# Removing the full barrier between the second and third phases: fine-grained waits, earlier small loads, a rotated PSUM ring and a deferred last tail

A Trainium2 kernel in raw Bass, reviewed for correctness before it was run.

## The reference

~~~python
import numpy as np
import jax
import jax.numpy as jnp
def _softmax(x, axis=-1):
    return jax.nn.softmax(x, axis=axis)
def _gelu(x):
    return jax.nn.gelu(x, approximate=True)
def _silu(x):
    return jax.nn.silu(x)
def _sigmoid(x):
    return jax.nn.sigmoid(x)
def _layernorm(x, axis=-1, eps=1e-05):
    m = jnp.mean(x, axis=axis, keepdims=True)
    v = jnp.var(x, axis=axis, keepdims=True)
    return (x - m) / jnp.sqrt(v + eps)
def _scatter_add(tgt, idx, src, axis=0):
    return tgt.at[idx].add(src)
def _segment_sum(src, seg, n):
    return jax.ops.segment_sum(src, seg, n)
kernel_name = 'mk_flamingo_gated_d2_seqx_r4_c6ae40'
def setup_inputs(seed: int=0):
    np.random.seed(seed)
    _w = jnp.asarray
    def _rec_inputs():
        import jax
        import jax.numpy as jnp
        _rk = jax.random.key(seed)
        x = -0.0002928 + 1 * jax.random.normal(jax.random.fold_in(_rk, 1), (16, 128, 512), jnp.float32)
        _lenS = 128 - jax.random.randint(jax.random.fold_in(_rk, 7), (16,), 0, max(1, 128 // 4) + 1, jnp.int32)
        _lenS2 = 128 - jax.random.randint(jax.random.fold_in(_rk, 8), (16,), 0, max(1, 128 // 4) + 1, jnp.int32)
        _ctx_512P = jax.random.normal(jax.random.fold_in(_rk, 11), (16, 16, 128), jnp.float32)
        _ctx_512c = jax.random.dirichlet(jax.random.fold_in(_rk, 511), 0.3 * jnp.ones((16,), jnp.float32), (16, 128))
        _ctx_512t = jnp.einsum('bsk,bkd->bsd', _ctx_512c, _ctx_512P)
        _ctx_512t = _ctx_512t * jax.lax.rsqrt(jnp.mean(jnp.square(_ctx_512t)) + 1e-12) * 0.953939
        ctx_512 = 0.000227908 + 0.99994 * (_ctx_512t + 0.3 * jax.random.normal(jax.random.fold_in(_rk, 611), (16, 128, 128), jnp.float32))
        _g = jax.random.normal(jax.random.fold_in(_rk, 9001), (2, 2), jnp.float32)
        _g = jnp.sign(_g) * jnp.maximum(jnp.abs(_g), 1.0) + (_g == 0) * 1.0
        g_xattn = _g[0]
        g_ffn = _g[1]
        return (x, ctx_512, g_xattn, g_ffn)
    x, ctx_512, g_xattn, g_ffn = _rec_inputs()
    def _L0_xattn_setup():
        import jax, jax.numpy as jnp
        import numpy as np
        B, S, L = (2, 256, 256)
        DIM_Q, H, K, D_C, D_CQ, R = (512, 16, 128, 128, 384, 64)
        def _rope_tables(seq_len, dim, dtype):
            inv_freq = 1.0 / 10000.0 ** (jnp.arange(0, dim, 2, dtype=dtype) / dim)
            t = jnp.arange(seq_len, dtype=dtype)
            freqs = t[:, None] * inv_freq[None, :]
            sin = jnp.repeat(jnp.sin(freqs), 2, axis=-1)
            cos = jnp.repeat(jnp.cos(freqs), 2, axis=-1)
            return (sin, cos)
        def _rotate_half(x):
            h = x.shape[-1] // 2
            return jnp.concatenate([-x[..., h:], x[..., :h]], axis=-1)
        key = jax.random.key(seed)
        ks = jax.random.split(key, 8)
        s_in = 1.0 / np.sqrt(DIM_Q)
        s_k = 1.0 / np.sqrt(K)
        s_cq = 1.0 / np.sqrt(D_CQ)
        s_c = 1.0 / np.sqrt(D_C)
        return {'hidden_q': jax.random.normal(ks[0], (B, S, DIM_Q), jnp.float32), 'kv_c': jax.random.normal(ks[1], (B, L, D_C), jnp.float32), 'Wq': jax.random.normal(ks[2], (H * K, DIM_Q), jnp.float32) * s_in, 'w_kc_q': jax.random.normal(ks[3], (H, K, D_CQ), jnp.float32) * s_k, 'w_kc_kv': jax.random.normal(ks[4], (H, K, D_C), jnp.float32) * s_k, 'W_qr': jax.random.normal(ks[5], (H, D_CQ, R), jnp.float32) * s_cq / np.sqrt(R), 'W_kr': jax.random.normal(ks[6], (H, D_C, R), jnp.float32) * s_c, 'Wo': jax.random.normal(ks[7], (DIM_Q, H * K), jnp.float32) * s_k}
    _L0_xattn_all = _L0_xattn_setup()
    _L0_xattn_in = {k: v for k, v in _L0_xattn_all.items() if k in ('Wq', 'w_kc_q', 'w_kc_kv', 'W_qr', 'W_kr', 'Wo')}
    del _L0_xattn_all
    def _L0_ffn_setup():
        import jax, jax.numpy as jnp
        import numpy as np
        E = 8
        K = 2
        D = 512
        F = 2048
        R = 16
        SCALING = 32.0 / 16.0
        def gelu_new(x):
            return jax.nn.gelu(x, approximate=True)
        key = jax.random.key(seed)
        ks = jax.random.split(key, 9)
        std = 0.02
        hidden_states = jax.random.normal(ks[0], (1, 256, D), dtype=jnp.float32)
        Wr = jax.random.normal(ks[1], (D, E), dtype=jnp.float32) * std
        br = jnp.zeros((E,), dtype=jnp.float32)
        W1 = jax.random.normal(ks[2], (D, F), dtype=jnp.float32) * std
        b1 = jnp.zeros((F,), dtype=jnp.float32)
        W2 = jax.random.normal(ks[3], (F, D), dtype=jnp.float32) * std
        b2 = jnp.zeros((D,), dtype=jnp.float32)
        A1 = jax.random.normal(ks[4], (E, R, D), dtype=jnp.float32) * std
        B1 = jax.random.normal(ks[5], (E, F, R), dtype=jnp.float32) * std
        A2 = jax.random.normal(ks[6], (E, R, F), dtype=jnp.float32) * std
        B2 = jax.random.normal(ks[7], (E, D, R), dtype=jnp.float32) * std
        return {'hidden_states': hidden_states, 'Wr': Wr, 'br': br, 'W1': W1, 'b1': b1, 'W2': W2, 'b2': b2, 'A1': A1, 'B1': B1, 'A2': A2, 'B2': B2}
    _L0_ffn_all = _L0_ffn_setup()
    _L0_ffn_in = {k: v for k, v in _L0_ffn_all.items() if k in ('Wr', 'br', 'W1', 'b1', 'W2', 'b2', 'A1', 'B1', 'A2', 'B2')}
    del _L0_ffn_all
    def _L1_xattn_setup():
        import jax, jax.numpy as jnp
        import numpy as np
        B, S, H, NH, L = (2, 512, 512, 16, 128)
        HD = H // NH
        key = jax.random.key(seed)
        k1, k2, k3, k4, k5 = jax.random.split(key, 5)
        scale = 0.02
        return {'q': jax.random.normal(k1, (B, S, H), dtype=jnp.float32), 'latent_kv': jax.random.normal(k2, (B, S, L), dtype=jnp.float32), 'Wq': jax.random.normal(k3, (H, H), dtype=jnp.float32) * scale, 'Wkv_expand': jax.random.normal(k4, (2 * H, L), dtype=jnp.float32) * scale, 'Wout': jax.random.normal(k5, (H, H), dtype=jnp.float32) * scale}
    _L1_xattn_all = _L1_xattn_setup()
    _L1_xattn_in = {k: v for k, v in _L1_xattn_all.items() if k in ('Wq', 'Wkv_expand', 'Wout')}
    del _L1_xattn_all
    def _L1_ffn_setup():
        import jax, jax.numpy as jnp
        import numpy as np
        B, S, D, K, R = (4, 512, 512, 8, 64)
        key = jax.random.key(seed)
        ks = jax.random.split(key, 7)
        x = jax.random.normal(ks[0], (B, S, D), dtype=jnp.float32)
        U = jax.random.normal(ks[1], (K, D, R), dtype=jnp.float32) * 0.02
        V = jax.random.normal(ks[2], (K, R, D), dtype=jnp.float32) * 0.02
        W1 = jax.random.normal(ks[3], (D, D), dtype=jnp.float32) * 0.02
        b1 = jnp.zeros((D,), dtype=jnp.float32)
        W2 = jax.random.normal(ks[4], (D, K), dtype=jnp.float32) * 0.02
        b2 = jnp.zeros((K,), dtype=jnp.float32)
        return {'x': x, 'U': U, 'V': V, 'W1': W1, 'b1': b1, 'W2': W2, 'b2': b2}
    _L1_ffn_all = _L1_ffn_setup()
    _L1_ffn_in = {k: v for k, v in _L1_ffn_all.items() if k in ('U', 'V', 'W1', 'b1', 'W2', 'b2')}
    del _L1_ffn_all
    return {'x': x, 'ctx_512': ctx_512, 'g_xattn': g_xattn, 'g_ffn': g_ffn, 'L0_xattn_Wq': _L0_xattn_in['Wq'], 'L0_xattn_w_kc_q': _L0_xattn_in['w_kc_q'], 'L0_xattn_w_kc_kv': _L0_xattn_in['w_kc_kv'], 'L0_xattn_W_qr': _L0_xattn_in['W_qr'], 'L0_xattn_W_kr': _L0_xattn_in['W_kr'], 'L0_xattn_Wo': _L0_xattn_in['Wo'], 'L0_ffn_Wr': _L0_ffn_in['Wr'], 'L0_ffn_br': _L0_ffn_in['br'], 'L0_ffn_W1': _L0_ffn_in['W1'], 'L0_ffn_b1': _L0_ffn_in['b1'], 'L0_ffn_W2': _L0_ffn_in['W2'], 'L0_ffn_b2': _L0_ffn_in['b2'], 'L0_ffn_A1': _L0_ffn_in['A1'], 'L0_ffn_B1': _L0_ffn_in['B1'], 'L0_ffn_A2': _L0_ffn_in['A2'], 'L0_ffn_B2': _L0_ffn_in['B2'], 'L1_xattn_Wq': _L1_xattn_in['Wq'], 'L1_xattn_Wkv_expand': _L1_xattn_in['Wkv_expand'], 'L1_xattn_Wout': _L1_xattn_in['Wout'], 'L1_ffn_U': _L1_ffn_in['U'], 'L1_ffn_V': _L1_ffn_in['V'], 'L1_ffn_W1': _L1_ffn_in['W1'], 'L1_ffn_b1': _L1_ffn_in['b1'], 'L1_ffn_W2': _L1_ffn_in['W2'], 'L1_ffn_b2': _L1_ffn_in['b2']}
def reference(x, ctx_512, g_xattn, g_ffn, L0_xattn_Wq, L0_xattn_w_kc_q, L0_xattn_w_kc_kv, L0_xattn_W_qr, L0_xattn_W_kr, L0_xattn_Wo, L0_ffn_Wr, L0_ffn_br, L0_ffn_W1, L0_ffn_b1, L0_ffn_W2, L0_ffn_b2, L0_ffn_A1, L0_ffn_B1, L0_ffn_A2, L0_ffn_B2, L1_xattn_Wq, L1_xattn_Wkv_expand, L1_xattn_Wout, L1_ffn_U, L1_ffn_V, L1_ffn_W1, L1_ffn_b1, L1_ffn_W2, L1_ffn_b2):
    import jax
    import jax.numpy as jnp
    def _L0_xattn_ref(hidden_q, kv_c, Wq, w_kc_q, w_kc_kv, W_qr, W_kr, Wo):
        import jax, jax.numpy as jnp
        import numpy as np
        B, S, L = (2, 256, 256)
        DIM_Q, H, K, D_C, D_CQ, R = (512, 16, 128, 128, 384, 64)
        def _rope_tables(seq_len, dim, dtype):
            inv_freq = 1.0 / 10000.0 ** (jnp.arange(0, dim, 2, dtype=dtype) / dim)
            t = jnp.arange(seq_len, dtype=dtype)
            freqs = t[:, None] * inv_freq[None, :]
            sin = jnp.repeat(jnp.sin(freqs), 2, axis=-1)
            cos = jnp.repeat(jnp.cos(freqs), 2, axis=-1)
            return (sin, cos)
        def _rotate_half(x):
            h = x.shape[-1] // 2
            return jnp.concatenate([-x[..., h:], x[..., :h]], axis=-1)
        b, s, _ = hidden_q.shape
        l = kv_c.shape[1]
        q_hk = (hidden_q @ Wq.T).reshape(b, s, H, K)
        q_big = jnp.einsum('bshk,hkq->bshq', q_hk, w_kc_q)
        sin, cos = _rope_tables(l, D_C, kv_c.dtype)
        kv_rope = kv_c * cos[None] + _rotate_half(kv_c) * sin[None]
        q_r = jnp.einsum('bshq,hqr->bhsr', q_big, W_qr)
        k_r = jnp.einsum('bld,hdr->bhlr', kv_rope, W_kr)
        scores = jnp.einsum('bhsr,bhlr->bhsl', q_r, k_r)
        attn = jax.nn.softmax(scores, axis=-1)
        ctx_c = jnp.einsum('bhsl,bld->bhsd', attn, kv_rope)
        ctx_lat = jnp.einsum('bhsd,hkd->bshk', ctx_c, w_kc_kv)
        out = ctx_lat.reshape(b, s, H * K) @ Wo.T
        return out
    def _L0_ffn_ref(hidden_states, Wr, br, W1, b1, W2, b2, A1, B1, A2, B2):
        import jax, jax.numpy as jnp
        import numpy as np
        E = 8
        K = 2
        D = 512
        F = 2048
        R = 16
        SCALING = 32.0 / 16.0
        def gelu_new(x):
            return jax.nn.gelu(x, approximate=True)
        B, S, Dm = hidden_states.shape
        x = hidden_states.reshape(-1, Dm)
        probs = jax.nn.softmax(x @ Wr + br, axis=-1)
        w, idx = jax.lax.top_k(probs, K)
        combine = jnp.einsum('tk,tke->te', w, jax.nn.one_hot(idx, E, dtype=x.dtype))
        base_h1 = x @ W1 + b1
        t1 = jnp.einsum('td,erd->ter', x, A1)
        l1 = jnp.einsum('ter,efr->tef', t1, B1) * SCALING
        a = gelu_new(base_h1[:, None, :] + l1)
        ca = a * combine[:, :, None]
        mix = ca.sum(axis=1)
        t2 = jnp.einsum('tef,erf->ter', ca, A2)
        l2 = jnp.einsum('ter,edr->td', t2, B2) * SCALING
        out = mix @ W2 + combine.sum(-1, keepdims=True) * b2 + l2
        return out.reshape(B, S, Dm)
    def _L1_xattn_ref(q, latent_kv, Wq, Wkv_expand, Wout):
        import jax, jax.numpy as jnp
        import numpy as np
        B, S, H, NH, L = (2, 512, 512, 16, 128)
        HD = H // NH
        b, sq, _ = q.shape
        sk = latent_kv.shape[1]
        qp = q @ Wq.T
        kv = latent_kv @ Wkv_expand.T
        k, v = jnp.split(kv, 2, axis=-1)
        qh = qp.reshape(b, sq, NH, HD).transpose(0, 2, 1, 3)
        kh = k.reshape(b, sk, NH, HD).transpose(0, 2, 1, 3)
        vh = v.reshape(b, sk, NH, HD).transpose(0, 2, 1, 3)
        inv_sqrt_d = 1.0 / jnp.sqrt(jnp.float32(HD))
        scores = jnp.einsum('bhqd,bhkd->bhqk', qh, kh) * inv_sqrt_d
        causal = jnp.tril(jnp.ones((sq, sk), dtype=bool))
        scores = jnp.where(causal, scores, jnp.finfo(scores.dtype).min)
        attn = jax.nn.softmax(scores, axis=-1)
        out = jnp.einsum('bhqk,bhkd->bhqd', attn, vh)
        out = out.transpose(0, 2, 1, 3).reshape(b, sq, H)
        return out @ Wout.T
    def _L1_ffn_ref(x, U, V, W1, b1, W2, b2):
        import jax, jax.numpy as jnp
        import numpy as np
        B, S, D, K, R = (4, 512, 512, 8, 64)
        h = jax.nn.relu(jnp.einsum('bsd,de->bse', x, W1) + b1)
        alpha = jax.nn.softmax(jnp.einsum('bse,ek->bsk', h, W2) + b2, axis=-1)
        vx = jnp.einsum('krd,bsd->bskr', V, x)
        uvx = jnp.einsum('kdr,bskr->bskd', U, vx)
        out = jnp.einsum('bsk,bskd->bsd', alpha, uvx)
        return out
    x = x + jnp.tanh(g_xattn[0]) * _L0_xattn_ref(_layernorm(x, axis=-1), ctx_512, L0_xattn_Wq, L0_xattn_w_kc_q, L0_xattn_w_kc_kv, L0_xattn_W_qr, L0_xattn_W_kr, L0_xattn_Wo)
    x = x + jnp.tanh(g_ffn[0]) * _L0_ffn_ref(_layernorm(x, axis=-1), L0_ffn_Wr, L0_ffn_br, L0_ffn_W1, L0_ffn_b1, L0_ffn_W2, L0_ffn_b2, L0_ffn_A1, L0_ffn_B1, L0_ffn_A2, L0_ffn_B2)
    x = x + jnp.tanh(g_xattn[1]) * _L1_xattn_ref(_layernorm(x, axis=-1), ctx_512, L1_xattn_Wq, L1_xattn_Wkv_expand, L1_xattn_Wout)
    x = x + jnp.tanh(g_ffn[1]) * _L1_ffn_ref(_layernorm(x, axis=-1), L1_ffn_U, L1_ffn_V, L1_ffn_W1, L1_ffn_b1, L1_ffn_W2, L1_ffn_b2)
    return x
_drawn_inputs = setup_inputs
def setup_inputs(seed=0):
    import zlib
    import numpy as np
    out = dict(_drawn_inputs(seed))
    spreads = {'g_ffn': (-1.0, 0.6),
     'L0_ffn_br': (0.0, 0.8),
     'L0_ffn_b1': (0.0, 0.8),
     'L0_ffn_b2': (0.0, 2.0),
     'L1_ffn_b1': (0.0, 2.0),
     'L1_ffn_b2': (0.0, 2.0)}
    factors = {'L0_ffn_Wr': 6.497,
     'L0_ffn_A1': 8.0,
     'L0_ffn_B1': 8.0,
     'L0_ffn_A2': 8.0,
     'L0_ffn_B2': 8.0,
     'L1_xattn_Wq': 64.0,
     'L1_ffn_U': 4.455,
     'L1_ffn_V': 4.486,
     'L1_ffn_W1': 8.0,
     'L1_ffn_W2': 8.0,
     'L1_xattn_Wkv_expand': 8.0,
     'L1_xattn_Wout': 8.0}
    for name, (base, spread) in spreads.items():
        noise = np.random.default_rng([zlib.crc32(name.encode()), seed]).standard_normal(out[name].shape)
        drawn = base * np.exp(spread * noise) if base else spread * noise
        out[name] = jnp.asarray(drawn.astype(out[name].dtype))
    for name, factor in factors.items():
        out[name] = (out[name] * factor).astype(out[name].dtype)
    return out
~~~

## The kernel before

This version passed the check below.

Parts that the change does not touch are left out, as marked.

~~~python
from contextlib import ExitStack
import numpy as np
import concourse.bass as bass
from concourse import mybir
ALU = mybir.AluOpType
ACT = mybir.ActivationFunctionType
AX = mybir.AxisListType.X
F32 = mybir.dt.float32
FR = mybir.dt.float32r
BF16 = mybir.dt.bfloat16
U32 = mybir.dt.uint32
NT = 2048
D = 512
NM = 4
EPS = 1e-5
NDS = 24
class Op:
    def __init__(self, eng, fn, waits):
        self.eng, self.fn, self.waits = eng, fn, waits
        self.marked = False
        self.sem = self.val = None
class Queue:
    def __init__(self, sem):
        self.sem, self.ops, self.held = sem, [], []
    def wait(self, *ops):
        self.held += flat(ops)
    def do(self, fn, *waits):
# ... lines 28 to 74 left out
def flat(ops):
# ... lines 76 to 82 left out
            out.append(o)
    return out
class Buf:
    def __init__(self, ap):
        self.ap, self.free = ap, []
class Ring:
    def __init__(self, bufs):
        self.bufs, self.n = bufs, 0
    def take(self):
        b = self.bufs[self.n % len(self.bufs)]
        self.n += 1
        return b
def build(nc, i, out):
    ctx = ExitStack()
    with ctx:
        def sem(name):
            return ctx.enter_context(nc.semaphore(name))
        def sb(name, shape, dt, st=None):
            return (st or ctx).enter_context(nc.sbuf_tensor(name, shape, dt))
        PE, DVE, AC, PL = (Queue(sem(n)) for n in ("s_pe", "s_dve", "s_act", "s_pool"))
        SP = DmaQueue([sem(f"s_dma{k}") for k in range(NDS)])
        bank = [Buf(ctx.enter_context(nc.psum_tensor(f"bank{k}", [128, 512], F32))) for k in range(8)]
        AR = sb("AR", [128, 32768], FR)
        XT0 = sb("XT0", [128, 4096], FR)
        STG = sb("STG", [128, 3456], F32)
        XR = sb("XR", [128, 5, 512], F32)
        ident = sb("ident", [128, 128], F32)
        g4 = sb("g4", [128, 4], F32)
        tg = sb("tg", [128, 4], F32)
        mhalf = sb("mhalf", [128, 4], F32)
        st6 = sb("st6", [128, 4, 6], F32)
        mv = sb("mv", [128, 2, 4, 2], F32)
        ve = sb("ve", [128, 2, 4], F32)
        rstd = sb("rstd", [128, 2, 4], F32)
        st12 = ExitStack()
        MSK = sb("MSK", [128, 2, 512], F32)
        rt = sb("rt", [128, 4, 8], F32)
        m8 = sb("m8", [128, 4, 8], F32)
        ix = sb("ix", [128, 4, 8], U32)
        ixf = rt
        MM = sb("MM", [128, 4, 24], F32)
        mA, mB, mR = MM[:, :, 0:8], MM[:, :, 8:16], MM[:, :, 16:24]
        brb = sb("brb", [128, 8], F32)
        io8 = sb("io8", [128, 8], F32)
        b1c = sb("b1c", [128, 16], F32)
        sc = sb("sc", [128, 4, 4], F32)
        w1c = sb("w1c", [128, 2, 4], F32)
        w12c = sb("w12c", [128, 2, 4], F32)
        TM = sb("TM", [128, 4, 512], FR, st12)
        WAB = sb("WAB", [128, 2112], FR, st12)
        SEL = sb("SEL", [128, 4, 128], FR, st12)
        with ExitStack() as st1:
            PT = sb("PT", [128, 2048], FR, st1)
            Pb = sb("Pb", [128, 1024], F32, st1)
            CT = sb("CT", [128, 2048], FR, st1)
            cs = sb("cs", [128, 2, 128], F32, st1)
            Msb = sb("Msb", [128, 128], F32, st1)
            sm = sb("sm", [128, 4, 8], F32, st1)
            sb("gap", [128, 608], F32, st1)
            Q = sb("Q", [128, 512], F32, st1)
            K = sb("K", [128, 512], F32, st1)
            kvr = sb("kvr", [128, 4, 128], F32, st1)
        AH = sb("AH", [128, 6144], FR, st12)
        BA = sb("BA", [128, 3, 4, 128], FR, st12)
        WAh, WAl, B2h, B2l = WAB[:, 0:544], WAB[:, 544:1088], WAB[:, 1088:1600], WAB[:, 1600:2112]
        scr = [nc.dram_tensor(f"scr{k}", [NT, D], F32, kind="Internal").ap() for k in range(3)]
        xs = [i["x"], scr[0], scr[1], scr[2], out]
        stored = [[None] * 16 for _ in range(5)]
        xr = Ring([Buf(XR[:, k, :]) for k in range(5)])
        slots = [Buf(STG[:, 512 * k:512 * k + 512]) for k in range(6)]
        def load(dst, src, *waits):
            return SP.do(lambda e: e.dma_start(dst, src), *waits)
        def mm(o, w, x, start, stop, *waits):
            return PE.do(lambda e: e.matmul(o, w, x, start=start, stop=stop, skip_group_check=True), *waits)
        def mm3(o, w, x, start, stop, *waits):
            mm(o, w[1], x[0], start, False, *waits)
            mm(o, w[0], x[1], False, False)
            return mm(o, w[0], x[0], False, stop)
        def tr(o, x, *waits):
            return PE.do(lambda e: e.transpose(o, x, ident[:, :]), *waits)
        def act(o, x, func, *waits, **kw):
            return AC.do(lambda e: e.activation(o, x, func, **kw), *waits)
# ... lines 165 to 169 left out
            return q.do(lambda e: e.tensor_scalar(out=o, in0=a, scalar1=s1, scalar2=s2, op0=op0, op1=op1), *waits)
        def stt(q, o, a, s, b, op0, op1, *waits):
            return q.do(lambda e: e.scalar_tensor_tensor(out=o, in0=a, scalar=s, in1=b, op0=op0, op1=op1), *waits)
        def copy(q, o, x, *waits):
            if q is AC:
                return act(o, x, ACT.Copy, *waits)
            return q.do(lambda e: e.tensor_copy(o, x), *waits)
        def red(o, x, op, *waits):
            return DVE.do(lambda e: e.tensor_reduce(out=o, in_=x, axis=AX, op=op), *waits)
        def recip(o, x, *waits):
            return DVE.do(lambda e: e.reciprocal(o, x), *waits)
        def split(hq, lq, hi, lo, x, *waits):
            h = copy(hq, hi, x, *waits)
            return tt(lq, lo, x, hi.bitcast(F32), ALU.subtract, h)
        def bc(ap, n):
            return ap.unsqueeze(2).to_broadcast([128, ap.shape[1], n])
        def wsplit(slot, src, n, hi, lo, *free, hq=None, rearr=None):
            raw = slot.ap[:, 0:n]
            ld = load(raw, src, slot.free)
            rv = rearr(raw) if rearr else raw
            op = split(hq or PL, PL, hi, lo, rv, ld, free)
            slot.free = [op]
            return op
        ld_id = load(ident[:, :], i["ident"])
        ld_g = load(g4[:, :], i["g4"])
        o_mh = PL.do(lambda e: e.memset(mhalf[:, :], -0.5))
        o_tg = act(tg[:, :], g4[:, :], ACT.Tanh, ld_g)
        PE.wait(ld_id)
        XTs = {0: Buf(XT0)}
        def halves(t, n):
            return t[:, 0:n], t[:, n:2 * n]
        lns = {}
        def ln_pre(ph, m, tb):
            par, t = (4 * ph + m) % 2, 4 * m + tb
            b = xr.take()
            ld = load(b.ap, xs[ph][128 * t:128 * t + 128, :], b.free, stored[ph][t])
            a1 = DVE.do(lambda e: e.bn_stats(st6[:, tb, :], b.ap), ld)
            a2 = DVE.do(lambda e: e.bn_aggr(mv[:, par, tb, :], st6[:, tb, :]), a1)
            a3 = ts(DVE, ve[:, par, tb:tb + 1], mv[:, par, tb, 1:2], EPS, None, ALU.add, None, a2)
            a4 = tt(PL, rstd[:, par, tb:tb + 1], ve[:, par, tb:tb + 1], mhalf[:, 0:1], ALU.pow, a3, o_mh)
            lns[ph, m, tb] = (b, a4)
        def ln_norm(ph, m, tb):
            par = (4 * ph + m) % 2
            b, a4 = lns[ph, m, tb]
            a5 = ts(DVE, b.ap, b.ap, mv[:, par, tb, 0:1], rstd[:, par, tb:tb + 1], ALU.subtract, ALU.mult, a4)
            lns[ph, m, tb] = (b, a5)
        def ln_turn(ph, m, tb, xt, ring):
            b, a5 = lns.pop((ph, m, tb))
            k = ring.take()
            for c in range(4):
                o = tr(k.ap[:, 128 * c:128 * c + 128], b.ap[:, 128 * c:128 * c + 128], k.free if c == 0 else None, a5)
            b.free = [o]
            v = xt.ap[:, :].rearrange("p (h c t) -> p h c t", h=2, c=4)[:, :, :, 128 * tb:128 * tb + 128]
            kv_ = k.ap[:, :].rearrange("p (c t) -> p c t", c=4)
            lo = split(AC, DVE, v[:, 0], v[:, 1], kv_, o, xt.free)
# ... lines 225 to 229 left out
        def xh(xt, c, sl=None):
# ... lines 231 to 233 left out
            return v[:, 0, c, sl], v[:, 1, c, sl]
        def last_ops():
            return [q.ops[-1] for q in (PE, DVE, AC, PL) if q.ops]
        def barrier():
            w = last_ops()
            for q in (DVE, AC, PL, SP):
                q.wait([x for x in w if x.eng is not q])
        def ar(o, n):
            return AR[:, o:o + n]
        XTs[1] = Buf(AR[:, 26624:30720])
        KVT = AR[:, 30720:31744]
        KVL = AR[:, 31744:32768]
        WKR = AR[:, 24576:26624]
        kvc = MSK[:, 0, :].rearrange("p (b d) -> p b d", b=4)
        tB = MSK[:, 1, :].rearrange("p (b d) -> p b d", b=4)
        ring4 = Ring(bank[4:8])
        for tb in range(4):
            ln_pre(0, 0, tb)
        ld_cs = load(cs[:, :, :], i["cs"])
        fr = {"kvc": [], "kvr": [], "tB": [], "KVT": [], "KVL": [], "Q": [], "K": [], "Pb": [[], []],
              "PT": [[], []], "CT": [[], []], "Msb": [], "sm": [[], []]}
        rd = {}
        def kv_rope(m):
            ld = load(kvc[:, :, :], i["ctx"][512 * m:512 * m + 512, :].rearrange("(b l) d -> l b d", b=4), fr["kvc"])
            cb = cs[:, 0, :].unsqueeze(1).to_broadcast([128, 4, 128])
            sl = cs[:, 1, 0:64].unsqueeze(1).to_broadcast([128, 4, 64])
# ... lines 260 to 280 left out
        AREG = [dict(ready=None, A=(ar(3072 * p, 512), ar(3072 * p + 512, 512)),
                     G=[(ar(3072 * p + 1024 + 512 * j, 512), ar(3072 * p + 2048 + 512 * j, 512)) for j in range(2)])
                for p in range(8)]
        sWq = Buf(STG[:, 0:1024])
        sKq = Buf(STG[:, 1024:1792])
        sKc = Buf(STG[:, 1792:2048])
        sWo = Buf(STG[:, 2048:3072])
        sWr = Buf(STG[:, 3072:3456])
        sBA = Buf(STG[:, 1024:1280])
        def prep_load(p):
            return [
                load(sKq.ap, i["kcqT"][p], sKq.free), load(sWr.ap, i["Wqr"][p], sWr.free),
                load(sWq.ap, i["Wq0"][p], sWq.free), load(sKc.ap, i["kckv"][p], sKc.free),
                load(sWo.ap, i["WoT"][p], sWo.free)]
        def prep_a(p, lds):
            kq = sKq.ap.rearrange("p (h c k) -> p h c k", h=2, c=3)
# ... lines 297 to 331 left out
        def p1_q(u):
            m, p = divmod(u, 8)
            xt = XTs[m % 2]
            hi, lo = AREG[p]["A"]
            k = ring4.take()
# ... lines 337 to 357 left out
        def p1_scores(u):
# ... lines 359 to 366 left out
            for j in range(2):
                S = sm[:, j, :]
                mx = red(S[:, 0:4], ks[j].ap[:, :].rearrange("p (b l) -> p b l", b=4), ALU.max, o, fr["sm"][j])
                nbs.append(ts(DVE, S[:, 0:4], S[:, 0:4], -1.0, None, ALU.mult, None, mx))
            for j in range(2):
                S, k = sm[:, j, :], ks[j]
                P_ = Pb[:, 512 * j:512 * j + 512]
                for b in range(4):
# ... lines 375 to 378 left out
                n_ = tt(PL, P_.rearrange("p (h l) -> p h l", h=4), P_.rearrange("p (h l) -> p h l", h=4), bc(S[:, 4:8], 128),
                        ALU.mult, r)
                fr["sm"][j] = [n_]
                ns.append(n_)
            return ns
        def p1_turn(ns):
            out_ = []
            for half in range(2):
# ... lines 387 to 390 left out
                fr["Pb"][half] = [o]
                hi, lo = PT[:, 512 * half:512 * half + 512], PT[:, 1024 + 512 * half:1536 + 512 * half]
                l = split(AC, DVE, hi, lo, k.ap[:, :], o, fr["PT"][half])
                k.free = [l]
                out_.append(l)
# ... lines 396 to 488 left out
        def router(es, par):
            S = lambda k: sc[:, k, :]
# ... lines 491 to 550 left out
        FB = [(ar(2048 * f, 512), ar(2048 * f + 512, 512), ar(2048 * f + 1024, 512), ar(2048 * f + 1536, 512))
# ... lines 552 to 595 left out
        NU = 32
# ... lines 597 to 660 left out
        p1_end = PE.ops[-1]
        ringZ = Ring([bank[6], bank[7]])
        AC.wait(f2["c"])
        DVE.wait(f2["c"])
        PE.wait(f2["c"])
        xt = XTs[0]
        AHf = [[AH[:, 3072 * k + 512 * j:3072 * k + 512 * j + 512] for j in range(6)] for k in range(2)]
        ahfree = [[fr["PT"], fr["Pb"]], [fr["CT"], fr["Msb"], fr["sm"]]]
        zb = {}
        def stA0(F):
# ... lines 671 to 685 left out
        def stB(F, g1):
# ... lines 687 to 693 left out
            H = AHf[F % 2]
# ... lines 695 to 705 left out
        def stCu(F, s2):
            f, H = F % 16, AHf[F % 2]
            A2 = (BA[:, F % 3, 2, :], BA[:, F % 3, 3, :])
            st, sp_ = f == 0, f == 15
            mm3(bank[4].ap[:, :], A2, (H[0], H[1]), st, sp_, s2, bank[4].free if st else None)
            o = mm3(bank[5].ap[:, :], A2, (H[2], H[3]), st, sp_, bank[5].free if st else None)
            bafree[F % 3] = [o]
            return o
        def stCm(F, s3, tbs):
            m, f = divmod(F, 16)
            H = AHf[F % 2]
            for b in tbs:
                s = slice(128 * b, 128 * b + 128)
                o = mm3(bank[b].ap[:, :], (H[4][:, s], H[5][:, s]), (FB[f][2], FB[f][3]), f == 0, False,
                        s3 if b == 0 else None, bank[b].free if f == 0 else None)
            if tbs[-1] == 3:
                ahfree[F % 2] = [o]
                if m == NM - 1:
                    flast[f] = o
        def stC(F, s2, s3):
            stCu(F, s2)
            stCm(F, s3, range(4))
        flast = [None] * 16
        def tail_a(o):
            a = tt(DVE, MSK[:, 0, :], MSK[:, 0, :], bank[4].ap[:, :], ALU.mult, o, rd["MSK"])
            bank[4].free = [a]
            b = tt(DVE, MSK[:, 1, :], MSK[:, 1, :], bank[5].ap[:, :], ALU.mult)
            bank[5].free = [b]
            return a, b
        def tail_b(ab):
            t = tt(DVE, MSK[:, 0, :], MSK[:, 0, :], MSK[:, 1, :], ALU.add, ab)
            s = split(AC, DVE, AHf[1][0], AHf[1][1], MSK[:, 0, :], t, ahfree[1])
            f2["MSK"] = [s]
            return s
        def tail_mm(s):
            os_ = []
            for tb in range(4):
                sl = slice(128 * tb, 128 * tb + 128)
                os_.append(mm3(bank[tb].ap[:, :], (AHf[1][0][:, sl], AHf[1][1][:, sl]), (B2h, B2l), False, True, s, wab))
            ahfree[1] = [os_[-1]]
            return os_
        def tail_load(m):
            bs = []
            for tb in range(4):
                t = 4 * m + tb
                b = xr.take()
                bs.append((b, load(b.ap, xs[1][128 * t:128 * t + 128, :], b.free, stored[1][t])))
            return bs
        def tail_x(m, bs):
            return [(b, stt(DVE, b.ap, b2b, w12c[:, m % 2, tb:tb + 1], b.ap, ALU.mult, ALU.add, ld, rd["w", m % 2], f2["c"]))
                    for tb, (b, ld) in enumerate(bs)]
        def tail_out(m, os_, bs):
            for tb in range(4):
                t = 4 * m + tb
                b, e = bs[tb]
                f = stt(DVE, b.ap, bank[tb].ap[:, :], w1c[:, m % 2, tb:tb + 1], b.ap, ALU.mult, ALU.add, e, os_[tb])
                bank[tb].free = [f]
                s_ = SP.do(lambda e, t=t, b=b: e.dma_start(xs[2][128 * t:128 * t + 128, :], b.ap), f)
                b.free = [s_]
                stored[2][t] = s_
        WV = (ar(0, 512), ar(512, 512))
        G3 = []
        for g in range(4):
            o = 1024 + 2304 * g
            G3.append(dict(Q=(ar(o, 512), ar(o + 512, 512)), K=(ar(o + 1024, 128), ar(o + 1152, 128)),
                           O=(ar(o + 1280, 512), ar(o + 1792, 512)), ready=[]))
# ... lines 772 to 777 left out
        def p3_piece():
            key, src, n, dst, last = pieces.pop(0)
            op = wsplit(slots[npc[0] % 2], src, n, *dst, flast[last])
            npc[0] += 1
            if key == "WV":
# ... lines 783 to 796 left out
        NF = 64
# ... lines 798 to 800 left out
        for F in range(NF):
            m, f_ = divmod(F, 16)
            nxt = (1, m + 1) if m + 1 < NM else (2, 0)
            if 10 <= f_ <= 13:
                ln_pre(*nxt, f_ - 10)
            if 11 <= f_ <= 14:
                ln_norm(*nxt, f_ - 11)
            if m == NM - 1 and f_ >= 6:
                for _ in range(2 if f_ % 2 else 1):
                    if pieces:
                        p3_piece()
            if f_ < 14:
                ss[F] = stB(F, g1s.pop(F))
                if tails:
                    mp, s, bs = tails.pop()
                    tail_out(mp, tail_mm(s), bs)
                if F + 1 not in zb:
                    stA0(F + 1)
# ... lines 819 to 834 left out
            else:
                bs = tail_load(m)
                s2, s3 = ss.pop(F - 1)
                ss[F] = stB(F, g1s.pop(F))
                stCu(F - 1, s2)
                ba_next(F)
                ln_turn(*nxt, 3, xt, Pick(zb[F - 1]))
                stCm(F - 1, s3, range(4))
                bs = tail_x(m, bs)
                if m + 1 < NM:
                    r7 = Ring([zb[F - 1], zb[F]])
                    lg, t1 = router_mm(r7)
                    fR = router(router_turn(lg, r7), (m + 1) % 2)
                s2, s3 = ss.pop(F)
                ab = tail_a(stCu(F, s2))
                ba_next(F + 1)
                if m + 1 < NM:
                    stA0(F + 1)
                    lM = mask_turn(fR, r7)
                    st = masks_a(t1, lM, Ring([bank[4], bank[5], zb[F]]))
                    stCm(F, s3, range(4))
                    s = tail_b(ab)
                    masks_b(st)
                    stA0(F + 2)
                    g1s[F + 1] = stA1(F + 1)
                    tails.append((m, s, bs))
                else:
                    stCm(F, s3, range(4))
                    tail_out(m, tail_mm(tail_b(ab)), bs)
            if f_ >= 1 and F < 16:
                fsplit(AC)
            if F < 16 and f_ >= 1 and p2ptr[0] < 16:
                fload(p2ptr[0], p1_end)
                p2ptr[0] += 1
        st12.close()
        P4o = 10240
        V4 = (ar(P4o, 2048), ar(P4o + 2048, 2048))
        U4 = (ar(P4o + 4096, 2048), ar(P4o + 6144, 2048))
        E4 = (ar(P4o + 8192, 2048), ar(P4o + 10240, 2048))
        while pieces:
            p3_piece()
        ctxb = xr.take()
        ld_cx = load(ctxb.ap.rearrange("p (b d) -> p b d", b=4), i["ctx"][0:512, :].rearrange("(b l) d -> l b d", b=4), ctxb.free)
        barrier()
        st3 = ExitStack()
        XTs[1] = Buf(AR[:, 22528:26624])
        XTs[1].free = last_ops()
        for s_ in slots[2:]:
            s_.free = last_ops()
        P3 = sb("P3", [128, 2, 2048], F32, st3)
        PT3 = sb("PT3", [128, 2048], F32, st3)
        Q3, K3 = MSK[:, 0, :], MSK[:, 1, :]
        V3 = sb("V3", [128, 4, 512], F32, st3)
        OT = AR[:, 28672:32768].rearrange("p (h g n) -> p h g n", h=2, g=4)
        CXT = AR[:, 26624:27648].rearrange("p (h n) -> p h n", h=2)
        XF = sb("XF", [128, 4, 512], F32, st3)
        xf = Ring([Buf(XF[:, k, :]) for k in range(4)])
        idb = sb("idb", [128, 128], BF16, st3)
        mkb = sb("mkb", [128, 128], BF16, st3)
        sm3 = sb("sm3", [128, 4, 8], F32, st3)
        ld3 = [load(idb[:, :], i["identb"]), load(mkb[:, :], i["maskb"])]
        PE.wait(ld3)
        f3 = {"Q": [], "K": [], "V": [], "OT": [], "CXT": [], "cx": [], "P": [[[] for _ in range(4)] for _ in range(2)],
              "PT": [[], [], [], []], "sm": [[], [], [], []]}
        ring8 = Ring(bank)
        SC3 = float(1.0 / np.sqrt(np.float32(32)))
        def p3_ctx_load(m):
            b = xr.take()
            return b, load(b.ap.rearrange("p (b d) -> p b d", b=4),
                           i["ctx"][512 * m:512 * m + 512, :].rearrange("(b l) d -> l b d", b=4), b.free)
        def p3_ctx(m, xb, ld):
            k = ring8.take()
            for b in range(4):
                s = slice(128 * b, 128 * b + 128)
                o = tr(k.ap[:, s], xb.ap[:, s], (k.free, ld) if b == 0 else None)
            xb.free = [o]
            l = split(AC, DVE, CXT[:, 0, :], CXT[:, 1, :], k.ap[:, :], o, f3["CXT"])
            k.free = [l]
            rd["CXT"] = l
        def p3_v(m):
            es = []
            for b in range(4):
                s = slice(128 * b, 128 * b + 128)
                k = ring8.take()
                o = mm3(k.ap[:, :], (CXT[:, 0, s], CXT[:, 1, s]), WV, True, True, k.free, rd["CXT"], rd["WV"])
                e = copy(AC if b % 2 else DVE, V3[:, b, :], k.ap[:, :], o, f3["V"])
                k.free = [e]
                es.append(e)
            rd["V", m] = es
        def p3_q(u, k, cs_):
            m, g = divmod(u, 4)
            xt = XTs[m % 2]
            hi, lo = G3[g]["Q"]
            for c in cs_:
# ... lines 929 to 932 left out
        def p3_qout(u, k, o):
            if u % 4 == 3:
                XTs[u // 4 % 2].free = [o]
            e = copy(AC, Q3[:, :], k.ap[:, :], o, f3["Q"])
            k.free = [e]
            rd["Q"] = e
        def p3_k(u):
            m, g = divmod(u, 4)
            k = ring8.take()
            o = mm3(k.ap[:, :], G3[g]["K"], (CXT[:, 0, :], CXT[:, 1, :]), True, True, k.free, rd["CXT"], G3[g]["ready"])
            if g == 3:
                f3["CXT"] = [o]
            e = copy(DVE, K3[:, :], k.ap[:, :], o, f3["K"])
            k.free = [e]
            rd["K"] = e
        def p3_scores(u):
            ks, ns, os_ = [ring8.take() for _ in range(4)], [], []
            kq = ring8.take() if u + 1 < 16 else None
            for half in range(2):
                for j in (2 * half, 2 * half + 1):
                    mm(ks[j].ap[:, :].rearrange("p (b l) -> p b l", b=4), idb[:, :],
                       mkb[:, :].unsqueeze(1).to_broadcast([128, 4, 128]), True, False, ks[j].free, rd["Q"], rd["K"])
                for b in range(4):
                    s = slice(128 * b, 128 * b + 128)
# ... lines 957 to 961 left out
            def largest(j):
                S, k = sm3[:, j, :], ks[j]
                mx = red(S[:, 0:4], k.ap[:, :].rearrange("p (h l) -> p h l", h=4), ALU.max, os_[j // 2], f3["sm"][j])
                return ts(DVE, S[:, 0:4], S[:, 0:4], -SC3, None, ALU.mult, None, mx)
            nbs = {0: largest(0), 1: largest(1)}
            for j in range(4):
                k, nb = ks[j], nbs[j]
                S = sm3[:, j, :]
                P_ = P3[:, u % 2, 512 * j:512 * j + 512]
                if j + 2 < 4:
                    nbs[j + 2] = largest(j + 2)
                for b in range(4):
                    e = act(P_[:, 128 * b:128 * b + 128], k.ap[:, 128 * b:128 * b + 128], ACT.Exp, nb,
                            f3["P"][u % 2][j] if b == 0 else None, bias=S[:, b:b + 1], scale=SC3, accum_out=S[:, 4 + b:5 + b])
                k.free = [e]
                r = recip(S[:, 4:8], S[:, 4:8], e)
                n_ = tt(DVE if j % 2 else PL, P_.rearrange("p (h l) -> p h l", h=4), P_.rearrange("p (h l) -> p h l", h=4),
                        bc(S[:, 4:8], 128), ALU.mult, r)
                f3["sm"][j] = [n_]
                ns.append(n_)
            f3["Q"] = f3["K"] = [o]
            if kq:
                p3_qout(u + 1, kq, oq)
            return ns
        def p3_turn(u, ns):
            es = []
            for b in range(4):
                k = ring8.take()
                for n in range(4):
                    s = slice(512 * b + 128 * n, 512 * b + 128 * n + 128)
                    o = tr(k.ap[:, 128 * n:128 * n + 128], P3[:, u % 2, s], (k.free, ns[b]) if n == 0 else None)
                f3["P"][u % 2][b] = [o]
                e = copy(AC if b % 2 else DVE, PT3[:, 512 * b:512 * b + 512], k.ap[:, :], o, f3["PT"][b])
                k.free = [e]
                es.append(e)
            return es
        def p3_av(u, pts):
            m, g = divmod(u, 4)
            k = ring8.take()
            for b in range(4):
                for j in range(4):
                    h = 4 * g + j
                    o = mm(k.ap[32 * j:32 * j + 32, 128 * b:128 * b + 128], V3[:, b, 32 * h:32 * h + 32],
                           PT3[:, 512 * j + 128 * b:512 * j + 128 * b + 128], True, True,
                           (k.free, pts, rd["V", m]) if j + b == 0 else None)
            f3["PT"] = [[o] for _ in range(4)]
            if g == 3:
                f3["V"] = [o]
            l = split(AC, DVE, OT[:, 0, g, :], OT[:, 1, g, :], k.ap[:, :], o, f3["OT"])
            k.free = [l]
            rd["OT", g] = l
        def p3_wo(m):
            for b in range(4):
                s = slice(128 * b, 128 * b + 128)
                k = ring8.take()
                for g in range(4):
                    o = mm3(k.ap[:, :], (OT[:, 0, g, s], OT[:, 1, g, s]), G3[g]["O"], g == 0, g == 3,
                            (k.free if g == 0 else None, rd["OT", g], G3[g]["Oready"]))
                final(2, m, b, tg[:, 2:3], o, k)
            f3["OT"] = [o]
        kq = ring8.take()
        p3_qout(0, kq, p3_q(0, kq, range(4)))
        p3_ctx(0, ctxb, ld_cx)
        p3_k(0)
        p3_v(0)
        w4 = []
        for kind, (hi, lo), name in (("E", E4, "W1E"), ("V", V4, "VT"), ("U", U4, "U")):
            for c in range(4):
                w4.append((kind, c, hi[:, 512 * c:512 * c + 512], lo[:, 512 * c:512 * c + 512], i[name][c]))
        r4 = {"E": [], "V": [], "U": []}
        n4 = [0]
        def w4_load():
            if w4:
                kind, c, hi, lo, src = w4.pop(0)
                r4[kind].append(wsplit(slots[n4[0] % 6], src, 512, hi, lo))
                n4[0] += 1
        ns_ = {}
        for u in range(18):
            m, g = divmod(u, 4)
            nxt = (2, m + 1, XTs[(m + 1) % 2]) if m + 1 < NM else (3, 0, XTs[0])
            tiles = ((0,), (1, 2), (3,))
            if u >= 2:
                pts = p3_turn(u - 2, ns_.pop(u - 2))
            if u < 16 and g < 3:
                for tb in tiles[g]:
                    ln_pre(nxt[0], nxt[1], tb)
            if 1 <= u <= 16:
                ns_[u - 1] = p3_scores(u - 1)
            if 0 < u < 16:
                p3_k(u)
            if u < 16 and g:
                for tb in tiles[g - 1]:
                    ln_turn(nxt[0], nxt[1], tb, nxt[2], ring8)
            if u < 16 and g == 3 and m + 1 < NM:
                p3_ctx(m + 1, *cxl)
            if u >= 2:
                p3_av(u - 2, pts)
            if u > 4 and g == 1 and m < NM:
                p3_v(m)
            if u < 16 and g == 3:
                final_load(2, m, xf)
            if u >= 2 and g == 1:
                p3_wo(m - 1)
            if u < 16 and g < 3:
                for tb in tiles[g]:
                    ln_norm(nxt[0], nxt[1], tb)
            if u < 16 and g == 2 and m + 1 < NM:
                cxl = p3_ctx_load(m + 1)
            if u >= 2:
                w4_load()
        while w4:
            w4_load()
        st3.close()
        barrier()
        st4 = ExitStack()
        H4 = sb("H4", [128, 4, 512], F32, st4)
        VX = sb("VX", [128, 2, 512], F32, st4)
        VT4 = AR[:, 0:2048].rearrange("p (b n) -> p b n", b=2)
        X4 = sb("X4", [128, 8, 512], F32, st4)
        x4ld, x4free = {}, [[] for _ in range(8)]
        w2s = sb("w2s", [128, 4, 8], F32, st4)
        b14 = sb("b14", [128, 4], F32, st4)
        b24 = sb("b24", [128, 8], F32, st4)
        al = sb("al", [128, 4, 8], F32, st4)
        s4 = sb("s4", [128, 2, 4], F32, st4)
        ld4 = [load(w2s[:, :, :], i["W2E"]), load(b14[:, :], i["b14"]), load(b24[:, :], i["b24"])]
        for q in (AC, DVE):
            q.wait(ld4)
        f4 = {"H": [], "VX": [[], []], "VT": [[], []], "al": []}
        h3 = lambda t, c: t[:, 512 * c:512 * c + 512]
        def p4_h(m):
            xt = XTs[m % 2]
            es = []
            for eb in range(4):
                k = ring8.take()
                for c in range(4):
                    s = slice(512 * eb + 128 * c, 512 * eb + 128 * c + 128)
                    o = mm3(k.ap[:, :], (E4[0][:, s], E4[1][:, s]), xh(xt, c), c == 0, c == 3,
                            (k.free, xt.ready, r4["E"][eb]) if c == 0 else None)
                e = act(H4[:, eb, :], k.ap[:, :], ACT.Relu, o, f4["H"], bias=b14[:, eb:eb + 1], scale=1.0)
                k.free = [e]
                es.append(e)
            return es
        def p4_logits(es):
            k = ring8.take()
            for tb in range(4):
                for c in range(4):
                    o = mm(k.ap[:, 8 * tb:8 * tb + 8], H4[:, c, 128 * tb:128 * tb + 128], w2s[:, c, :], c == 0, c == 3,
                           (k.free, es, ld4) if tb + c == 0 else None)
            f4["H"] = [o]
            a = tt(DVE, al[:, :, :], k.ap[:, 0:32].rearrange("p (t k) -> p t k", t=4),
                   b24[:, :].unsqueeze(1).to_broadcast([128, 4, 8]), ALU.add, o, f4["al"])
            k.free = [a]
            a = red(s4[:, 0, :], al[:, :, :], ALU.max, a)
# ... lines 1116 to 1120 left out
        def ln4_load(m):
            for tb in range(4):
                t, n = 4 * m + tb, 4 * (m % 2) + tb
                x4ld[t] = load(X4[:, n, :], xs[3][128 * t:128 * t + 128, :], x4free[n], stored[3][t])
        def ln4_pre(m, tb):
            par, t = m % 2, 4 * m + tb
# ... lines 1127 to 1137 left out
        def p4_vx(m, tb, a):
            xt = XTs[m % 2]
            k = ring8.take()
            for c in range(4):
                o = mm3(k.ap[:, :], xh(xt, c, slice(128 * tb, 128 * tb + 128)), (h3(V4[0], c), h3(V4[1], c)), c == 0, c == 3,
# ... lines 1143 to 1151 left out
        def p4_turn(tb, e):
            k = ring8.take()
            for c in range(4):
                o = tr(k.ap[:, 128 * c:128 * c + 128], VX[:, tb % 2, 128 * c:128 * c + 128], (k.free, e) if c == 0 else None)
# ... lines 1156 to 1159 left out
        def p4_out(m, tb, l):
            k = ring8.take()
            for c in range(4):
                s, s2 = slice(128 * c, 128 * c + 128), slice(512 + 128 * c, 640 + 128 * c)
# ... lines 1164 to 1168 left out
            k.free = [f]
            s_ = SP.do(lambda e: e.dma_start(xs[4][128 * t:128 * t + 128, :], X4[:, n, :]), f)
            x4free[n] = [s_]
            stored[4][t] = s_
        ln4_load(0)
        last = None
        for m in range(NM):
            es = p4_h(m)
            if last:
                p4_out(m - 1, 2, last[2])
                p4_out(m - 1, 3, last[3])
            a = p4_logits(es)
            more = m + 1 < NM
            if more:
                ln4_load(m + 1)
# ... lines 1184 to 1187 left out
            for tb in range(5):
# ... lines 1189 to 1194 left out
                if more and tb < 4:
                    ln_turn(3, m + 1, tb, XTs[(m + 1) % 2], ring8)
                if more and tb < 2:
                    ln4_pre(m + 1, tb + 2)
                if 2 <= tb < 4:
                    p4_out(m, tb - 2, ls[tb - 2])
            last = ls
        p4_out(NM - 1, 2, last[2])
        p4_out(NM - 1, 3, last[3])
        st4.close()
        for q in (PE, DVE, AC, PL):
            q.number()
        block = ctx.enter_context(nc.Block())
        @block.tensor
        def _(e):
            PE.emit(e)
        @block.vector
        def _(e):
# ... lines 1213 to 1231 left out
def kernel(**inputs):
# ... lines 1233 to 1235 left out
    I = {k: np.asarray(v) for k, v in inputs.items()}
    C = np.ascontiguousarray
# ... lines 1238 to 1266 left out
    a["U"] = C(I["L1_ffn_U"].transpose(0, 2, 1).reshape(4, 128, D))
    a["W2E"] = C(I["L1_ffn_W2"].reshape(4, 128, 8).transpose(1, 0, 2))
    a["b14"] = C(I["L1_ffn_b1"].reshape(4, 128).T)
    a["b24"] = rows(I["L1_ffn_b2"])
    a["ident"] = np.eye(128, dtype=np.float32)
    a["identb"] = np.eye(128).astype(ml_dtypes.bfloat16)
    a["maskb"] = np.triu(np.full((128, 128), -1e30), 1).astype(ml_dtypes.bfloat16)
    a["cs"] = rope_tables()
    sel = np.zeros((24, 4, 128), np.float32)
# ... lines 1276 to 1283 left out
    for name, v in a.items():
        arrays[f"in_{name}_dram"] = v
        aps[name] = nc.dram_tensor(f"in_{name}_dram", v.shape, mybir.dt.from_np(v.dtype), kind="ExternalInput").ap()
    out = nc.dram_tensor("out_0_dram", (NT, D), F32, kind="ExternalOutput").ap()
# ... lines 1288 to 1291 left out
~~~

## The change

The change lets the third phase (the second attention) start while the second phase (the LoRA-expert FFN) is still finishing. The all-engine barrier goes away. The first query, context and key projections are issued ahead of the last FFN tail, and an `ends` list taken after that tail guards buffers such as P3, PT3, V3, OT and XF that are laid over second-phase memory. The identity and mask tiles become permanent, the fourth phase's small weights are loaded early, and `ring8` is rotated to begin at banks 6 and 7, which the FFN no longer needs.

~~~diff
--- before.py
+++ after.py
@@ -106,8 +106,10 @@
         XT0 = sb("XT0", [128, 4096], FR)
         STG = sb("STG", [128, 3456], F32)
         XR = sb("XR", [128, 5, 512], F32)
         ident = sb("ident", [128, 128], F32)
+        idb = sb("idb", [128, 128], BF16)
+        mkb = sb("mkb", [128, 128], BF16)
         g4 = sb("g4", [128, 4], F32)
         tg = sb("tg", [128, 4], F32)
         mhalf = sb("mhalf", [128, 4], F32)
         st6 = sb("st6", [128, 4, 6], F32)
@@ -193,9 +195,9 @@
         ld_id = load(ident[:, :], i["ident"])
         ld_g = load(g4[:, :], i["g4"])
         o_mh = PL.do(lambda e: e.memset(mhalf[:, :], -0.5))
         o_tg = act(tg[:, :], g4[:, :], ACT.Tanh, ld_g)
-        PE.wait(ld_id)
+        PE.wait(ld_id, load(idb[:, :], i["identb"]), load(mkb[:, :], i["maskb"]))
         XTs = {0: Buf(XT0)}
         def halves(t, n):
             return t[:, 0:n], t[:, n:2 * n]
         lns = {}
@@ -859,9 +861,9 @@
                     g1s[F + 1] = stA1(F + 1)
                     tails.append((m, s, bs))
                 else:
                     stCm(F, s3, range(4))
-                    tail_out(m, tail_mm(tail_b(ab)), bs)
+                    last_tail = tail_b(ab), bs
             if f_ >= 1 and F < 16:
                 fsplit(AC)
             if F < 16 and f_ >= 1 and p2ptr[0] < 16:
                 fload(p2ptr[0], p1_end)
@@ -874,30 +876,23 @@
         while pieces:
             p3_piece()
         ctxb = xr.take()
         ld_cx = load(ctxb.ap.rearrange("p (b d) -> p b d", b=4), i["ctx"][0:512, :].rearrange("(b l) d -> l b d", b=4), ctxb.free)
-        barrier()
+        w2s = sb("w2s", [128, 4, 8], F32)
+        b14 = sb("b14", [128, 4], F32)
+        b24 = sb("b24", [128, 8], F32)
         st3 = ExitStack()
-        XTs[1] = Buf(AR[:, 22528:26624])
-        XTs[1].free = last_ops()
-        for s_ in slots[2:]:
-            s_.free = last_ops()
         P3 = sb("P3", [128, 2, 2048], F32, st3)
         PT3 = sb("PT3", [128, 2048], F32, st3)
         Q3, K3 = MSK[:, 0, :], MSK[:, 1, :]
         V3 = sb("V3", [128, 4, 512], F32, st3)
         OT = AR[:, 28672:32768].rearrange("p (h g n) -> p h g n", h=2, g=4)
         CXT = AR[:, 26624:27648].rearrange("p (h n) -> p h n", h=2)
         XF = sb("XF", [128, 4, 512], F32, st3)
         xf = Ring([Buf(XF[:, k, :]) for k in range(4)])
-        idb = sb("idb", [128, 128], BF16, st3)
-        mkb = sb("mkb", [128, 128], BF16, st3)
         sm3 = sb("sm3", [128, 4, 8], F32, st3)
-        ld3 = [load(idb[:, :], i["identb"]), load(mkb[:, :], i["maskb"])]
-        PE.wait(ld3)
-        f3 = {"Q": [], "K": [], "V": [], "OT": [], "CXT": [], "cx": [], "P": [[[] for _ in range(4)] for _ in range(2)],
-              "PT": [[], [], [], []], "sm": [[], [], [], []]}
-        ring8 = Ring(bank)
+        f3 = {"Q": [last_tail[0]], "K": [last_tail[0]], "CXT": [flast[15]],}
+        ring8 = Ring([bank[(k + 6) % 8] for k in range(8)])
         SC3 = float(1.0 / np.sqrt(np.float32(32)))
         def p3_ctx_load(m):
             b = xr.take()
             return b, load(b.ap.rearrange("p (b d) -> p b d", b=4),
@@ -1022,8 +1017,15 @@
         kq = ring8.take()
         p3_qout(0, kq, p3_q(0, kq, range(4)))
         p3_ctx(0, ctxb, ld_cx)
         p3_k(0)
+        tail_out(NM - 1, tail_mm(last_tail[0]), last_tail[1])
+        ends = last_ops()
+        f3.update({"V": ends, "OT": ends, "P": [[ends] * 4, [ends] * 4], "PT": [ends] * 4, "sm": [ends] * 4})
+        XTs[1] = Buf(AR[:, 22528:26624])
+        for b in [XTs[1]] + slots[2:] + xf.bufs:
+            b.free = ends
+        ld4 = [load(w2s[:, :, :], i["W2E"], ends), load(b14[:, :], i["b14"]), load(b24[:, :], i["b24"])]
         p3_v(0)
         w4 = []
         for kind, (hi, lo), name in (("E", E4, "W1E"), ("V", V4, "VT"), ("U", U4, "U")):
             for c in range(4):
@@ -1078,14 +1080,10 @@
         VX = sb("VX", [128, 2, 512], F32, st4)
         VT4 = AR[:, 0:2048].rearrange("p (b n) -> p b n", b=2)
         X4 = sb("X4", [128, 8, 512], F32, st4)
         x4ld, x4free = {}, [[] for _ in range(8)]
-        w2s = sb("w2s", [128, 4, 8], F32, st4)
-        b14 = sb("b14", [128, 4], F32, st4)
-        b24 = sb("b24", [128, 8], F32, st4)
         al = sb("al", [128, 4, 8], F32, st4)
         s4 = sb("s4", [128, 2, 4], F32, st4)
-        ld4 = [load(w2s[:, :, :], i["W2E"]), load(b14[:, :], i["b14"]), load(b24[:, :], i["b24"])]
         for q in (AC, DVE):
             q.wait(ld4)
         f4 = {"H": [], "VX": [[], []], "VT": [[], []], "al": []}
         h3 = lambda t, c: t[:, 512 * c:512 * c + 512]
~~~

## The check

The check is the build for the chip, then a run in the instruction-level simulator with its race detector on. The run must end, and the outputs must be finite and agree with the reference within bounds. The ways it can end:

A. it passes
B. a data race: two accesses to the same memory (SBUF, PSUM or DRAM) that nothing orders, a PSUM bank conflict among them
C. a semaphore race: a wait that different increments can meet, or an increment or clear that is not ordered with a wait and can change what the wait sees
D. deadlock or hang: instructions wait on each other for ever, whether the build finds the cycle, the simulator stops, or the run times out
E. NaN or inf turns up in an output or on the way
F. wrong values: finite, but they differ from the reference by more than the check allows
G. a read of memory that was never written or still holds another tile's data, or an access out of bounds
H. the build refuses the kernel: no space, an operand or instruction that the hardware rules do not allow, or a check of the builder such as low-precision accumulation
I. the chip stops the program with an error

## The review, before the run

**Emission order at the boundary.** At F = 63 the code now stops at `last_tail = tail_b(ab), bs`. It then emits `p3_q(0)`, `p3_qout`, `p3_ctx(0)` and `p3_k(0)`, and only afterwards `tail_out(NM - 1, tail_mm(last_tail[0]), last_tail[1])`. Whatever the tail still needs must survive those four calls.

**PSUM banks (least trust).** `stCm` accumulates the FFN output of token block `b` in `bank[b]`, b = 0..3, through f = 15 with stop False. `tail_mm` then adds the B2 term to banks 0..3 with start False, and `tail_out` reads them. So banks 0..3 are live until `tail_out`. Banks 4 and 5 are free after `tail_a`; banks 6 and 7 are the Z ring.

The new ring is `Ring([bank[(k + 6) % 8] for k in range(8)])`, in the order 6, 7, 0, 1, and so on. Takes before the tail:
- `kq = ring8.take()` gets bank 6.
- `p3_ctx` gets bank 7.
- `p3_k(0)` gets bank 0.

Bank 0 still holds the unfinished output of token block 0. Its `free` is the stale read from the m = 2 tail, so `k.free` blocks nothing. `p3_k` writes all 128 × 512 words with start True, which destroys the partial sum.

Next, `tail_mm` issues `mm3(bank[tb].ap...)` into bank 0 with waits `s, wab` only. `s` is the DVE operation ending `tail_b`, which is earlier in the DVE queue than `copy(DVE, K3[:, :], k.ap[:, :], o, f3["K"])`. `k.free = [e]` records that copy, but `tail_mm` never looks at `bank[tb].free`. PE therefore writes bank 0 directly after the K matmuls, while DVE reads K from the same bank, and nothing orders the two. This is an unordered PE write against a DVE read. The Trainium skill's page "PSUM — Partial Sum Buffer" treats two engines on one bank and quadrant as a collision. Even with lucky timing, token block 0 of the last group would be K plus the B2 term.

A ring starting at bank 4 would give 4, 5, 6 to these three takes and avoid this.

**MSK reused as Q3 and K3.** `f3["Q"]` and `f3["K"]` hold `s`. It follows both the add that reads MSK[:, 1] and the ACT copy that reads MSK[:, 0]. Safe.

**CXT over AR 26624:27648.** This is the W1 half of FB[13]. `flast[15]` is the last `stCm` matmul, later in PE order than any reader. Safe.

**SBUF overlays.** P3 lies over TM and WAB, PT3 over the end of WAB, SEL and part of AH, V3 over part of AHf[0] and AHf[1][0], and XF over AHf[1] from the end of AHf[1][0] into AHf[1][4]. All first writes wait for `ends`, taken after `tail_mm`, through `f3["P"]`, `["PT"]`, `["V"]`, `["sm"]` and `xf.bufs`. OT and XTs[1] get `ends` too. Safe.

**w2s, b14, b24 over TM.** Only the first load names `ends`, but SP issues in order, so the next two follow that wait. Later readers wait on `ld4`. Safe.

**w4 loads.** Slots 0 and 1 do not get `ends`. The PL splits into AR 10240:22528 sit behind PL's normalisation of P3 in an in-order queue, which already follows score matmuls issued after the tail. Safe.

**XR ring.** The four tail tiles and `ctxb` fill five buffers. `tail_out` sets the tail buffers' `free` before `ln_pre` in the u loop takes the first of them. Safe.

**Space.** Two 256-byte tiles raise the first-phase peak to about 227.4 kB per partition against 229,376 bytes. It probably fits.

**Keys and waits.** `f3.update` supplies V, OT, P, PT and sm before first use. Every wait names an earlier-emitted operation, so no cycle appears. `PE.wait` covers `idb` and `mkb`.

The detector should object at bank 0 before outputs are compared; otherwise the values are wrong.

A 2%, B 82%, C 1%, D 1%, E 1%, F 9%, G 1%, H 2%, I 1%

Forecast: B

## The result

The version failed with a data race.

~~~text
PsumBankConflict: PSUM bank conflict (core 0): DVE READ(bank0) and the earlier PE WRITE(bank0) both use PSUM bank 0, partitions 0-31, and nothing orders them: the earlier instruction is PE instruction #4946 and engine DVE is only synchronized with PE instructions through #4943. Two engines may not access one 2048-byte PSUM bank within the same 32-partition quadrant at the same time, reads included and whether or not their bytes overlap (here partitions 0-127 on PE and 0-127 on DVE): the bank is one single-ported RAM per partition and the hardware does not arbitrate. On trn2 the NEFF runs to completion and NRT reports TRAINIUM_NC_ERROR_TYPE_PSUM_COLLISION (NRT_EXEC_COMPLETED_WITH_ERR, code 1004), a colliding read can return corrupted data and a colliding Activation or DVE write is mostly dropped; measured for every pairing of a PE write, an Activation read or write and a DVE read or write in one block, clean across quadrants and across banks. Order the two with a semaphore wait, or put them on different banks. (neuron-cc's scheduler fences such pairs, in a pass concourse does not run; Tile serializes the accesses to each PSUM bank.)
Prior Instruction I-5720 :  PE Matmult out=[dt.float32@bank0_set:[[512, 128], [1, 512]]] in=[dt.float32r@WAB_set+1088:[[2112, 128], [1, 512]], dt.float32r@AH_set+3072:[[6144, 128], [1, 128]]] start_tensor_calc=False stop_tensor_calc=True tile_size=(128, 128) tile_position=(0, 0)  update:S[s_pe]++1
Current Instruction I-10712 : DVE TensorCopy wait:S[s_dve]>=1263 out=[dt.float32@MSK_set+512:[[1024, 128], [1, 512]]] in=[dt.float32@bank0_set:[[512, 128], [1, 512]]]  update:S[s_dve]++1
~~~

## The repair

A later version passed the same check. Against the failing version:

~~~diff
--- before.py
+++ after.py
@@ -885,19 +885,19 @@
         PT3 = sb("PT3", [128, 2048], F32, st3)
         Q3, K3 = MSK[:, 0, :], MSK[:, 1, :]
         V3 = sb("V3", [128, 4, 512], F32, st3)
         OT = AR[:, 28672:32768].rearrange("p (h g n) -> p h g n", h=2, g=4)
         CXT = AR[:, 26624:27648].rearrange("p (h n) -> p h n", h=2)
         XF = sb("XF", [128, 4, 512], F32, st3)
         xf = Ring([Buf(XF[:, k, :]) for k in range(4)])
         sm3 = sb("sm3", [128, 4, 8], F32, st3)
         f3 = {"Q": [last_tail[0]], "K": [last_tail[0]], "CXT": [flast[15]],}
-        ring8 = Ring([bank[(k + 6) % 8] for k in range(8)])
+        ring8 = Ring([bank[k] for k in (6, 7, 4, 5, 0, 1, 2, 3)])
         SC3 = float(1.0 / np.sqrt(np.float32(32)))
         def p3_ctx_load(m):
             b = xr.take()
             return b, load(b.ap.rearrange("p (b d) -> p b d", b=4),
                            i["ctx"][512 * m:512 * m + 512, :].rearrange("(b l) d -> l b d", b=4), b.free)
         def p3_ctx(m, xb, ld):
             k = ring8.take()
             for b in range(4):
                 s = slice(128 * b, 128 * b + 128)
~~~

## Why

The fault comes from two parts of the change that work together. The change replaced the tail call at F = 63 with `last_tail = tail_b(ab), bs`. It then placed `tail_out(NM - 1, tail_mm(last_tail[0]), last_tail[1])` after `p3_q`, `p3_qout`, `p3_ctx(0, ctxb, ld_cx)` and `p3_k(0)`. At that point banks 0..3 still hold the FFN sums that `stCm` built up through f = 15 with stop False. The new ring, `Ring([bank[(k + 6) % 8] for k in range(8)])`, hands out 6, 7, 0, 1 and so on. Three takes come before the tail: `kq` gets bank 6, `p3_ctx` gets bank 7, and `p3_k(0)` gets bank 0.

`p3_k` does wait on `k.free`. For bank 0, however, that list holds only the read made by the tail of m = 2, which was set when `tail_out` ran early in m = 3. `stCm` never marks the bank as taken, so nothing holds `p3_k` back. Its `mm3(..., True, True, ...)` overwrites the whole bank.

`tail_mm` follows next on PE. For tb = 0 it issues three matmuls into `bank[0]` with waits `s, wab` only. It does not look at `bank[tb].free`, where `p3_k` has just recorded its DVE copy `e`. PE therefore has no reason to wait for that copy.

The tool's message matches this step by step.
- The prior instruction reads `WAB_set+1088`, which is B2h, and `AH_set+3072` over 128 columns, which is `AHf[1][0]` for tb = 0. It has stop True. It is therefore the last of the three tail matmuls of token block 0, PE #4946.
- The current instruction is a DVE copy from bank 0 into `MSK_set+512`, which is K3.
- DVE is synchronized with PE through #4943. Counting back three from #4946 gives the last matmul of `p3_k`, which is the `o` that the copy waits for.

There is a second harm behind the race. `p3_k` wiped the partial sum of token block 0, so even a well-ordered run would have given K plus the B2 term for that block. The affected rows are those of t = 12, rows 1536 to 1663 of the FFN result. The simulator stopped at the race, so this value error was not run. Adding only a wait on `bank[tb].free` in `tail_mm` would order the reported pair and leave that loss in place (not run).

The repair is one line: `Ring([bank[k] for k in (6, 7, 4, 5, 0, 1, 2, 3)])`. The three early takes become 6, 7 and 4. Bank 4 was emptied by `tail_a`, which sets `bank[4].free = [a]`, and `p3_k` waits on that. `p3_v(0)` then takes 5, 0, 1, 2. By then `tail_out` has been emitted and has set `bank[tb].free = [f]`, so banks 0..2 are handed over with a correct wait. Bank 3 follows in the same way. This cures both the race and the lost sum, because no ring take reuses banks 0..3 before the tail has read them.

No other line differs between the failing version and the one that passed. The removed barrier, the `ends` lists, the early small loads and the permanent `idb` and `mkb` therefore needed no change and passed as they stand. The evidence does not show how much of K3 the early tail matmuls would have spoiled, since that depends on timing.

## On a chip

It would do harm on a chip. The skill's PSUM page says that a PE write against a VectorE read on one bank and quadrant at the same time raises `PSUM_COLLISION` (status 1004) and can return wrong data. The code also shows that `p3_k` overwrites the live sum of token block 0 whatever the timing (not run).

## The review in hindsight

The review was right, and the step that decided it was counting the ring takes before the tail: "`p3_k(0)` gets bank 0." It compared that with the banks `tail_mm` still needed. It then noticed that `bank[0].free` was stale and that `tail_mm` never reads `free`, which gave both the unordered pair and the overwritten sum. The pair it named, PE tail matmuls against the DVE copy into K3, is the pair the tool printed. It also saw that the race would stop the run before the outputs were compared, and so chose B over F.

Its suggested ring starting at bank 4 also keeps the early takes off banks 0..3, but that was not run. The repair kept 6 and 7 first and put 4 and 5 next. The SBUF overlays, small loads and space that it judged safe, or in the case of space probable, are unchanged in the version that passed.

## What to carry to other kernels

When a barrier goes and a consumer is moved later, list the PSUM banks that still hold an open sum at each moved call. Count the ring takes in between by bank number. A `free` list cannot hold back a user that does not read it, and it cannot guard a use that is not recorded in it: here `stCm` reads it at f = 0 alone and records nothing, and `tail_mm` does neither. If a take lands on a live bank, change which bank is taken, or move the take behind the sum's last read with a wait on it, because a wait added to the tail matmuls alone would order the accesses and still lose the sum.
